# A change to a kernel

A Trainium2 kernel in raw Bass. Each change is traced through the code before it is run; then its result is given, and at the end why.

## The inputs

From the reference program:

~~~python
kernel_name = 'mk_seq_postln_d1_jaxref_r8_02c4b4'
_drawn_inputs = setup_inputs
def setup_inputs(seed: int=0):
    np.random.seed(seed)
    _w = jnp.asarray
    def _L0_attn_setup():
        import jax, jax.numpy as jnp
        import numpy as np
        DIM = 128
        HEADS = 16
        DIM_HEAD = DIM // HEADS
        LATENT = DIM // 4
        SCALE = DIM_HEAD ** (-0.5)
        key = jax.random.key(seed)
        ks = jax.random.split(key, 8)
        B, S = (2, 256)
        init = lambda k, shape, fan_in: jax.random.normal(k, shape, jnp.float32) * fan_in ** (-0.5)
        return {'x': jax.random.normal(ks[0], (B, S, DIM), jnp.float32), 'Wq': init(ks[1], (DIM, DIM), DIM), 'bq': jnp.zeros((DIM,), jnp.float32), 'Wl': init(ks[2], (DIM, LATENT), DIM), 'bl': jnp.zeros((LATENT,), jnp.float32), 'Wk': init(ks[3], (LATENT, DIM), LATENT), 'bk': jnp.zeros((DIM,), jnp.float32), 'Wv': init(ks[4], (LATENT, DIM), LATENT), 'bv': jnp.zeros((DIM,), jnp.float32), 'Wo': init(ks[5], (DIM, DIM), DIM), 'bo': jnp.zeros((DIM,), jnp.float32)}
    _L0_attn_in = _L0_attn_setup()
    def _L0_ffn_setup():
        import jax, jax.numpy as jnp
        import numpy as np
        B, L, H, E, FF, C = (4, 256, 128, 8, 512, 2)
        key = jax.random.key(seed)
        ks = jax.random.split(key, 6)
        s = 0.02
        return {'x': jax.random.normal(ks[0], (B, L, H), dtype=jnp.float32), 'Wg': jax.random.normal(ks[1], (H, E), dtype=jnp.float32) * s, 'W1': jax.random.normal(ks[2], (E, H, FF), dtype=jnp.float32) * s, 'b1': jnp.zeros((E, FF), dtype=jnp.float32), 'W2': jax.random.normal(ks[3], (E, FF, H), dtype=jnp.float32) * s, 'b2': jnp.zeros((E, H), dtype=jnp.float32)}
    _L0_ffn_in = _L0_ffn_setup()
    _d = {'L0_attn_x': _L0_attn_in['x'], 'L0_attn_Wq': _L0_attn_in['Wq'], 'L0_attn_bq': _L0_attn_in['bq'], 'L0_attn_Wl': _L0_attn_in['Wl'], 'L0_attn_bl': _L0_attn_in['bl'], 'L0_attn_Wk': _L0_attn_in['Wk'], 'L0_attn_bk': _L0_attn_in['bk'], 'L0_attn_Wv': _L0_attn_in['Wv'], 'L0_attn_bv': _L0_attn_in['bv'], 'L0_attn_Wo': _L0_attn_in['Wo'], 'L0_attn_bo': _L0_attn_in['bo'], 'L0_ffn_Wg': _L0_ffn_in['Wg'], 'L0_ffn_W1': _L0_ffn_in['W1'], 'L0_ffn_b1': _L0_ffn_in['b1'], 'L0_ffn_W2': _L0_ffn_in['W2'], 'L0_ffn_b2': _L0_ffn_in['b2']}
    _x0 = _d['L0_attn_x']
    _d['L0_attn_x'] = jax.random.normal(jax.random.fold_in(jax.random.key(seed), 1), (16, 256, 128), dtype=_x0.dtype)
    del _x0
    return _d
def setup_inputs(seed=0):
    import zlib
    import numpy as np
    out = dict(_drawn_inputs(seed))
    spreads = {'L0_attn_bq': (0.0, 0.436),
     'L0_attn_bl': (0.0, 0.1),
     'L0_attn_bk': (0.0, 0.8),
     'L0_attn_bv': (0.0, 0.1),
     'L0_attn_bo': (0.0, 0.1),
     'L0_ffn_b1': (0.0, 0.427),
     'L0_ffn_b2': (0.0, 0.1)}
    factors = {}
    for name, (base, spread) in spreads.items():
        noise = np.random.default_rng([zlib.crc32(name.encode()), seed]).standard_normal(out[name].shape)
        drawn = base * np.exp(spread * noise) if base else spread * noise
        out[name] = jnp.asarray(drawn.astype(out[name].dtype))
    for name, factor in factors.items():
        out[name] = (out[name] * factor).astype(out[name].dtype)
    return out
~~~

## The kernel

This version passes the check below. Parts that the changes do not touch are left out, as marked.

~~~python
from contextlib import ExitStack
import concourse.bass as bass
from concourse import mybir
P = 128
ALU = mybir.AluOpType
ACT = mybir.ActivationFunctionType
AX = mybir.AxisListType.X
F32 = mybir.dt.float32
F32R = mybir.dt.float32r
BF16 = mybir.dt.bfloat16
F16 = mybir.dt.float16
I32 = mybir.dt.int32
U32 = mybir.dt.uint32
BATCHES, SEQ, D = 16, 256, 128
HEADS, DH, LATENT = 16, 8, 32
EXPERTS, FF = 8, 512
TOKENS = BATCHES * SEQ
CAPACITY = TOKENS * 2 // EXPERTS
TILES = TOKENS // P
PAIRS = BATCHES // 2
NPART = TILES * EXPERTS
SCALE = DH ** -0.5
EPS = 1e-5
NR = NG = 4
TERMS = 3
GATED = D + EXPERTS
CHUNKS = CAPACITY // P
SEARCH_STEPS = 12
FBLK = FF // P
HOT_PARTS = 8
ID_BASE = TOKENS // 2
PREP_AT = {0: "latent", 1: "q", 2: "k", 11: "v"}
TURN_AT = {12: "xT"}
MAX_AT = {3: "max3", 6: "max0", 10: "max1", 13: "max2"}
TAIL_AT = {5: "norm", 7: "oT", 9: "y", 14: "xcT", 15: "logits"}
BANK = {"first_xT": 0, "latent": 0, "q": 1, "k": 0, "max3": 1, "norm": 1, "max0": 0, "oT": 1, "y": 1, "max1": 0,
        "v": 1, "xT": 1, "max2": 0, "xcT": 1, "logits": 0}
READS = {"k": "latent", "v": "latent", "oT": "norm", "y": "oT", "logits": "xcT"}
OFFSET, SLOT = [0, DH + 1, 2 * (DH + 1), 0], [0, 0, 0, 1]
FIRST_BANK = [k % 3 for k in range(HEADS - 1)] + [1]
FIRST_AGO = [next(a for a in range(1, 5) if FIRST_BANK[(k - a) % HEADS] == FIRST_BANK[k]) for k in range(HEADS)]
def half_jobs(prep, turn, nxt, tail):
    jobs = {}
    if prep:
        jobs.update(PREP_AT)
    if turn:
        jobs.update(TURN_AT)
    jobs.update({s: j for s, j in MAX_AT.items() if nxt or j == "max3"})
    if tail:
        jobs.update(TAIL_AT)
    return sorted(jobs.items())
def uses(jobs):
    return [sum(BANK[j] == bank for j in jobs) for bank in range(2)]
PROLOGUE = ["first_xT", "latent", "q", "k", "v", "xT", "max0", "max1", "max2"]
FIRST = [half_jobs(True, False, True, False), half_jobs(False, True, True, True)]
MIDDLE = [half_jobs(True, False, True, True), half_jobs(False, True, True, True)]
LAST_BUT_ONE = [half_jobs(True, False, True, True), half_jobs(False, False, True, True)]
LAST = [half_jobs(False, False, True, True), half_jobs(False, False, False, True)]
N_FIRST, N_MIDDLE, N_LAST_BUT_ONE, N_LAST = (
    uses([j for h in body for _, j in h]) for body in (FIRST, MIDDLE, LAST_BUT_ONE, LAST))
BASE_FIRST = uses(PROLOGUE)
BASE_MIDDLE = [b + n for b, n in zip(BASE_FIRST, N_FIRST)]
BASE_LAST_BUT_ONE = [b + (PAIRS - 3) * n for b, n in zip(BASE_MIDDLE, N_MIDDLE)]
BASE_LAST = [b + n for b, n in zip(BASE_LAST_BUT_ONE, N_LAST_BUT_ONE)]
BASE_END = [b + n for b, n in zip(BASE_LAST, N_LAST)]
def numbers(jobs, base):
    base, out = list(base), {}
    for job in jobs:
        out[job] = base[BANK[job]]
        base[BANK[job]] = base[BANK[job]] + 1
    return out
# ... lines 72 to 84 left out
        before = uses([j for _, j in body[0]]) if side else [0, 0]
# ... lines 86 to 88 left out
        self.after = (side + 1) % 2
        self.after_pair = n + side
class Count:
    def __init__(self):
        self.value = 0
    def next(self):
        self.value += 1
        return self.value
def passed(engine, waits):
    engine.sem_inc(waits, 1)
def run_pairs(engine, body):
    for side in range(2):
        body(Half(0, side))
    with engine.Fori(1, PAIRS - 2) as n:
        for side in range(2):
            body(Half(n, side))
    for n in (PAIRS - 2, PAIRS - 1):
        for side in range(2):
            body(Half(n, side))
def post_ln_layer(nc, x, Wq, bq, Wl, bl, Wk, bk, Wv, bv, Wo, bo, Wg, W1, b1, W2, b2, out):
    with ExitStack() as ctx:
        def sb(name, shape, dt=F32):
            return ctx.enter_context(nc.sbuf_tensor(name, shape, dt))
        def psum(name, shape):
            return ctx.enter_context(nc.psum_tensor(name, shape, F32))
        def sem(name):
            return ctx.enter_context(nc.semaphore(name))
        q_split = nc.dram_tensor("q_split", [PAIRS, NR, TERMS, DH, NG, 2, SEQ], F32, kind="Internal").ap()
        k_split = nc.dram_tensor("k_split", [PAIRS, NR, TERMS, DH, NG, 2, SEQ], F32, kind="Internal").ap()
        x1_table = nc.dram_tensor("x1_table", [TOKENS, GATED], F32, kind="Internal").ap()
        summed = nc.dram_tensor("summed", [TOKENS, D], F32, kind="Internal").ap()
        banks = psum("banks", [P, 8, 512])
        ps_first, ps_job = banks[:, 0:3], banks[:, 3:5]
        ps_second = banks[:, 5:7]
        ps_pv = banks[:, 7].rearrange("p (r i) -> p r i", r=2)
        ps_up, ps_turn = banks[:, 0:4], banks[:, 4]
        ps_a = ps_job[:, 0]
        ident = sb("ident", [P, P])
# ... lines 127 to 154 left out
        probs = sb("probs", [P, 8, 2 * SEQ])
# ... lines 156 to 182 left out
        shift_ones, indices_set, linked_step = sem("shift_ones"), sem("indices_set"), sem("linked_step")
# ... lines 184 to 196 left out
        same_e, same_eb = sb("same_e", [P, P]), sb("same_eb", [P, P], BF16)
        before_b = sb("before_b", [P, P], BF16)
        upper_b, ones_b = sb("upper_b", [P, P], BF16), sb("ones_b", [P, P], BF16)
        gt, ge = sb("gt", [P, TILES, EXPERTS], BF16), sb("ge", [P, TILES, EXPERTS], BF16)
        tie, sel = sb("tie", [P, TILES, EXPERTS], BF16), sb("sel", [P, TILES, EXPERTS], BF16)
        gt_sum, gt_all = sb("gt_sum", [P, EXPERTS], BF16), sb("gt_all", [P, EXPERTS])
        tile_sum = sb("tile_sum", [P, 2, 2], BF16)
        rank = sb("rank", [P, TILES, EXPERTS])
        off_slot, slot = sb("off_slot", [P, NPART]), sb("slot", [P, NPART], I32)
        slot_a, slot_b = sb("slot_a", [P, NPART], I32), sb("slot_b", [P, NPART], I32)
        iota32_i, iota32 = sb("iota32_i", [P, 32], I32), sb("iota32", [P, 32])
        token_i, token_id = sb("token_i", [P, TILES], I32), sb("token_id", [P, TILES])
        hot_a = probs[:].bitcast(F16).rearrange("p a b -> p (a b)").rearrange("p (t e s) -> p t e s", t=TILES, e=EXPERTS)
        hT = sb("hT", [P, 2, FBLK, 512])
        hot_b = hT[:].bitcast(F16).rearrange("p a b c -> p (a b c)").rearrange("p (t e s) -> p t e s", t=TILES, e=EXPERTS)
        picked, index = sb("picked", [P, 2, 32]), sb("index", [P, EXPERTS, CHUNKS], U32)
        hits = hT[:, 0, 0:3, 0:P].bitcast(BF16)
        from_index, to_index = sb("from_index", [P, 2, CHUNKS], U32), sb("to_index", [P, 2, CHUNKS], U32)
        w1_buf, w2_buf = sb("w1_buf", [P, 2, FF]), sb("w2_buf", [P, 2, FBLK, D])
        taken = sb("taken", [P, 2, CHUNKS, GATED])
        gates = sb("gates", [P, 2, CHUNKS])
        takenT = kq_full
        y_sum = sb("y_sum", [P, 2, 4, D])
        y_out = v_ones[:].rearrange("p s j h c -> p (s j h c)").rearrange("p (s k d) -> p s k d", s=2, k=CHUNKS)
        f_stats, f_mv = sb("f_stats", [P, TILES, 6]), sb("f_mv", [P, TILES, 2])
        f_sd, f_rstd, f_bias = sb("f_sd", [P, TILES]), sb("f_rstd", [P, TILES]), sb("f_bias", [P, TILES])
        var_rooted, rstd_made, lg_made = sem("var_rooted"), sem("rstd_made"), sem("lg_made")
        tensor_step, vector_step = sem("tensor_step"), sem("vector_step")
        counted, totalled, found = sem("counted"), sem("totalled"), sem("found")
        hot_a_made, hot_b_made, hot_id_made = sem("hot_a_made"), sem("hot_b_made"), sem("hot_id_made")
        rows_scaled, gates_made, table_out = sem("rows_scaled"), sem("gates_made"), sem("table_out")
        sum_out = sem("sum_out")
        w_in = [sem(f"w_in{i}") for i in range(2)]
        from_set, to_set, gates_kept = sem("from_set"), sem("to_set"), sem("gates_kept")
        taken_in = [sem(f"taken_in{i}") for i in range(4)]
        turned, turned_copied = sem("turned"), sem("turned_copied")
        up_full, gelu_done = sem("up_full"), sem("gelu_done")
        down_full, y_summed, y_made = sem("down_full"), sem("y_summed"), sem("y_made")
        added = [sem(f"added{i}") for i in range(2)]
# ... lines 236 to 238 left out
        block = ctx.enter_context(nc.Block())
        def last_free(engine, job, uses_of):
            number = uses_of[job]
            if not (type(number) is int and number == 0):
                engine.wait_ge(job_free[BANK[job]], number)
        def made(engine, job, uses_of):
            engine.wait_ge(job_full[BANK[job]], uses_of[job] + 1)
        def copied_out(engine, job, uses_of):
            engine.wait_ge(job_free[BANK[job]], uses_of[job] + 1)
# ... lines 248 to 250 left out
        N_WEIGHTS, N_LATE = 8, 5
        QT = TILES // 4
        @block.sync
        def _(sp):
# ... lines 255 to 267 left out
            def store_split(pair):
                for cut, stored, parts, dram in ((k_cut, k_stored, (k_hi, k_lo, k_hi), k_split),
                                                 (q_cut, q_stored, (q_hi, q_hi, q_lo), q_split)):
                    sp.wait_ge(cut, pair + 1)
                    for t, part in enumerate(parts):
                        sp.dma_start(dram[pair, :, t].rearrange("r d g s i -> r (d g s i)"),
                                     part[:].bitcast(F32)).then_inc(stored, 16)
            def load_k(pair, side):
                for r in range(NR):
                    sp.dma_start(k_first[32 * r + DH:32 * r + 32, side].rearrange("p g i -> p (g i)").bitcast(F32),
                                 k_split[pair, r, :, :, :, side].rearrange("t d g i -> (t d) g i")
                                 ).then_inc(k_first_in[side], 16)
            def load_x(pair):
                sp.dma_start(x_pair[:], x_tiled[:, bass.ds(4 * pair, 4)]).then_inc(x_pair_in, 16)
            def load_q(pair, side, r):
                sp.dma_start(q_stack[32 * r + DH:32 * r + 32, side, r].rearrange("p g i -> p (g i)").bitcast(F32),
                             q_split[pair, r, :, :, :, side].rearrange("t d g i -> (t d) g i")).then_inc(q_in[r], 16)
            def load_shift(job, uses_of, side):
                r = int(job[3])
                copied_out(sp, job, uses_of)
                sp.dma_start(q_stack[32 * r:32 * r + 1, side, r].rearrange("p g i -> p (g i)").bitcast(F32),
                             shift_t[:, r, :].bitcast(F32)).then_inc(shift_in[r], 16)
            STORES = 16 * TERMS
# ... lines 291 to 325 left out
            def load_expert(e, side):
                sp.dma_start(w1_buf[:, side], W1[e]).then_inc(w_in[side], 16)
                sp.dma_start(w2_buf[:, side], W2[e].rearrange("(c f) h -> f c h", f=P)).then_inc(w_in[side], 16)
# ... lines 329 to 348 left out
        def _(pool):
# ... lines 350 to 360 left out
            for r in range(NR):
                at = OFFSET[r] + DH
                ins = g.memset(v_ones[:, :, :, NG * r:NG * r + NG, at:at + 1], 1.0)
            ins.then_inc(consts_set, 1)
            def split(uses_of):
                for job, full, hi, lo_, done in (("k", k_full, k_hi, k_lo, k_cut), ("q", q_full, q_hi, q_lo, q_cut)):
                    copied_out(pool, job, uses_of)
                    passed(pool, pool_waits)
                    g.tensor_tensor(lo_[:], full, hi[:].bitcast(F32), ALU.subtract).then_inc(done, 1)
            def copy_v(batch, side):
                passed(pool, pool_waits)
                src = v_stage[:, 2 * side:2 * side + 2].rearrange("p j (h d) -> p j h d", h=HEADS)
                for r in range(NR):
                    heads = slice(NG * r, NG * r + NG)
                    g.tensor_copy(v_ones[:, side, :, heads, OFFSET[r]:OFFSET[r] + DH], src[:, :, heads]).then_inc(v_ready, 1)
            def keep_centred(batch):
                pool.wait_ge(centred, 2 * batch + 2)
                passed(pool, pool_waits)
                g.tensor_copy(xc_all[:, bass.ds(2 * batch, 2)], xc[:]).then_inc(xc_kept, 1)
# ... lines 380 to 382 left out
            g.iota(iota32_i[:], pattern=[[1, 32]], base=0, channel_multiplier=0).then_inc(indices_set, 1)
            g.iota(token_i[:], pattern=[[P, TILES]], base=-ID_BASE, channel_multiplier=1).then_inc(indices_set, 1)
            g.memset(ones_b[:], 1.0).then_inc(indices_set, 1)
            pool.wait_ge(indices_set, 6)
# ... lines 387 to 394 left out
            g.tensor_tensor(rows[:, :, 0:D], rows[:, :, 0:D], bo_all[:].unsqueeze(1).to_broadcast([P, TILES, D]),
                            ALU.add).then_inc(rows_biased, 1)
            def half(h):
                if h.side == 0:
# ... lines 399 to 402 left out
                        split(h.uses)
                elif h.ahead:
                    pool.wait_ge(pv_done, 4 * h.b)
                    copied_out(pool, "v", h.side_0)
                    copy_v(h.b + 1, 0)
                if h.prev:
                    keep_centred(h.b - 1)
            run_pairs(pool, half)
            keep_centred(BATCHES - 1)
            for q in range(HOT_PARTS):
                ts = slice(q * TILES // HOT_PARTS, (q + 1) * TILES // HOT_PARTS)
                pool.wait_ge(hot_b_made, q + 1)
                ids = token_id[:, ts].unsqueeze(2).unsqueeze(3).to_broadcast([P, TILES // HOT_PARTS, EXPERTS, 32])
                g.tensor_tensor(hot_b[:, ts], hot_b[:, ts], ids, ALU.mult).then_inc(hot_id_made, 1)
            pool.wait_ge(found, 1)
            pool.wait_ge(table_out, 16)
            pool.wait_ge(sum_out, 16)
            def gather(n, side, again):
                e = 2 * n + side
                if again:
                    pool.wait_ge(turned, 2 * e - 2)
                    pool.wait_ge(gates_kept, e - 1)
                    passed(pool, pool_waits)
                g.tensor_copy(from_index[:, side], index[:, bass.ds(e, 1)].rearrange("p o c -> p (o c)")).then_inc(from_set, 1)
                pool.wait_ge(from_set, e + 1)
                passed(pool, pool_waits)
                for c in range(CHUNKS):
                    g.indirect_dma_start(taken[:, side, c], None, x1_table,
                                         bass.IndirectOffsetOnAxis(ap=from_index[:, side, c:c + 1], axis=0)
                                         ).then_inc(taken_in[2 * side + c // 4], 16)
            def scatter(n, side, first=False):
                e = 2 * n + side
                if not (type(n) is int and n == 0):
                    pool.wait_ge(added[side], 16 * CHUNKS * n)
                    passed(pool, pool_waits)
                g.tensor_copy(to_index[:, side], index[:, bass.ds(e, 1)].rearrange("p o c -> p (o c)")).then_inc(to_set, 1)
                pool.wait_ge(to_set, e + 1)
                if not first:
                    before = 16 * CHUNKS * (n if side == 0 else n + 1)
                    pool.wait_ge(added[1 - side], before)
                for c in range(CHUNKS):
                    pool.wait_ge(y_made, 8 * e + c + 1)
                    passed(pool, pool_waits)
                    g.indirect_dma_start(summed, bass.IndirectOffsetOnAxis(ap=to_index[:, side, c:c + 1], axis=0),
                                         y_out[:, side, c], None, compute_op=ALU.add).then_inc(added[side], 16)
            gather(0, 0, False)
            gather(0, 1, False)
            for side in range(2):
                gather(1, side, True)
                scatter(0, side, first=(side == 0))
            with pool.Fori(2, EXPERTS // 2) as n:
                for side in range(2):
                    gather(n, side, True)
                    scatter(n - 1, side)
            for side in range(2):
                scatter(EXPERTS // 2 - 1, side)
        @block.scalar
        def _(act):
            s = nc.scalar
            act.wait_ge(weights_in, 16 * N_WEIGHTS)
            act.dma_start(rows[:, :, 0:D], x_tiled).then_inc(rows_in, 16)
            def evacuate(job, uses_of):
                if job not in ("first_xT", "xT", "latent", "k", "q", "v", "oT", "xcT"):
# ... lines 466 to 480 left out
                else:
                    ins = s.copy(xcT[:], bank[:, 0:SEQ])
                ins.then_inc(job_free[BANK[job]], 1)
            def keep_k(pair, side):
                act.wait_ge(k_first_in[side], 64 * (pair + 1))
                s.activation(k_second[:, side], k_first[:, side], ACT.Identity,
                             bias=shift_rows[:, 0:1]).then_inc(k_kept, 1)
            act.wait_ge(consts_set, 3)
            s.activation(warm[:], eps_col[:, 0:1], ACT.Exp).then_inc(warmed, 1)
            act.wait_ge(bias_out, 1)
            act.wait_ge(shift_ones, 1 + NR)
            in_prologue = numbers(PROLOGUE, [0, 0])
            for job in PROLOGUE:
                evacuate(job, in_prologue)
            keep_k(0, 0)
            def half(h):
                for k in range(HEADS):
                    r, gg = divmod(k, NG)
                    head = 16 * h.b + k
                    if k in h.jobs:
                        job = h.jobs[k]
                        if job in ("k", "q"):
                            act.wait_ge(k_cut if job == "k" else q_cut, h.n + 1)
                            act.wait_ge(k_stored if job == "k" else q_stored, 16 * TERMS * (h.n + 1))
                        if job == "v":
                            act.wait_ge(v_ready, NR * (h.b + 2))
                        evacuate(job, h.uses)
                    act.wait_ge(second_full, head + 1)
                    if gg == 0 and (h.prev or r >= 2):
                        act.wait_ge(pv_done, 4 * h.b + r - 1)
                    s.activation(probs[:, 4 * (r % 2) + gg], ps_second[:, k % 2], ACT.Exp,
                                 scale=SCALE).then_inc(exp_done, 1)
                    if k == 5 and h.nxt:
                        keep_k(h.after_pair, h.after)
                    if k == 15:
                        act.wait_ge(pv_done, 4 * h.b + 3)
                        if h.prev:
                            made(act, "norm", h.uses)
# ... lines 519 to 522 left out
            evacuate("xcT", at_end)
            act.wait_ge(var_kept, BATCHES)
            s.activation(rstd[:], var_all[:], ACT.Sqrt, bias=eps_col[:, 0:1]).then_inc(var_rooted, 1)
            act.wait_ge(rstd_made, 1)
            act.wait_ge(xc_kept, BATCHES)
            with act.Fori(0, TILES) as t:
                s.activation(rows[:, bass.ds(t, 1), 0:D].rearrange("p o d -> p (o d)"),
                             xc_all[:, bass.ds(t, 1)].rearrange("p o d -> p (o d)"),
                             ACT.Copy, scale=rstd[:, bass.ds(t, 1)]).then_inc(rows_scaled, 1)
            act.wait_ge(lg_made, 1)
            s.activation(rows[:, :, D:GATED], lg[:], ACT.Sigmoid).then_inc(gates_made, 1)
            act.wait_ge(b1_out, 1)
            def gelu(n, blk):
                for f in range(FBLK):
                    act.wait_ge(up_full, 16 * n + 4 * blk + f + 1)
                    if f == 0 and not (type(n) is int and blk < 2):
                        act.wait_ge(down_full, 4 * n + blk - 1)
                    passed(act, act_waits)
                    s.activation(hT[:, blk % 2, f], ps_up[:, f], ACT.Gelu,
                                 bias=b1_cols[:, bass.ds(FBLK * (2 * n + blk // 2) + f, 1)]).then_inc(gelu_done, 1)
            for blk in range(4):
# ... lines 544 to 547 left out
            def normalise(q):
                act.wait_ge(f_biased, q + 1)
                for t in range(QT * q, QT * (q + 1)):
                    s.activation(xc_all[:, t], xc_all[:, t], ACT.Identity, scale=f_rstd[:, t:t + 1],
                                 bias=f_bias[:, t:t + 1]).then_inc(f_done, 1)
            for q in range(4):
                act.wait_ge(f_averaged, QT * (q + 1))
                s.activation(f_sd[:, q * QT:(q + 1) * QT].unsqueeze(2), f_mv[:, q * QT:(q + 1) * QT, 1:2], ACT.Sqrt,
                             bias=eps_col[:, 0:1]).then_inc(f_rooted, 1)
# ... lines 557 to 560 left out
        def _(pe):
# ... lines 562 to 568 left out
            mm.then_inc(bias_made, 1)
            def run_job(job, uses_of, batch, tail_batch=None):
                last_free(pe, job, uses_of)
                if job in READS:
# ... lines 573 to 627 left out
            def pv(batch, side, r):
                for j in range(2):
                    for gg in range(NG):
                        mm = t_.matmul(ps_pv[32 * gg:32 * gg + 32, SLOT[r]], v_ones[:, side, j, NR * r + gg],
                                       probs[:, 4 * (r % 2) + gg, j * SEQ:(j + 1) * SEQ],
                                       start=(j == 0 and r in (0, 3)), stop=(j == 1 and r in (2, 3)),
                                       tile_position=(0, 32 * gg), skip_group_check=True)
                mm.then_inc(pv_done, 1)
# ... lines 636 to 690 left out
            t_.transpose(ps_second[:, 0, 0:EXPERTS * FBLK], b1_rows[:],
                         ident[0:EXPERTS * FBLK, 0:EXPERTS * FBLK]).then_inc(tensor_step, 1)
            pe.wait_ge(lg_made, 1)
            for i in range(2):
                mm = t_.transpose(ps_a[:, i * P:(i + 1) * P], lg[:, 16 * i:16 * i + 16].rearrange("p t e -> p (t e)"), ident[:])
            mm.then_inc(tensor_step, 1)
            pe.wait_ge(vector_step, stepped.next())
            t_.transpose(ps_pv[0:1, 0, 0:P], abs_col[:], ident[:]).then_inc(tensor_step, 1)
            pe.wait_ge(vector_step, stepped.next())
            t_.matmul(ps_a[:, 0:1], ones[0:1, :], bound[:], start=True, stop=True).then_inc(tensor_step, 1)
            for n in range(SEARCH_STEPS):
                pe.wait_ge(counted, 3 * n + 3)
                t_.matmul(ps_pv[:, 0, 0:3], same_eb[:], counts[:], start=True, stop=True).then_inc(totalled, 1)
            pe.wait_ge(vector_step, stepped.next())
            t_.matmul(ps_a[:, 0:2 * EXPERTS], ones[:], lo_hi[:].rearrange("p a e -> p (a e)"), start=True,
                      stop=True).then_inc(tensor_step, 1)
            pe.wait_ge(vector_step, stepped.next())
            t_.matmul(ps_pv[:, 0, 0:EXPERTS], ones_b[:], gt_sum[:], start=True, stop=True).then_inc(tensor_step, 1)
            def prefix(mask, which):
                flat = mask[:].rearrange("p t e -> p (t e)")
                for i in range(2):
                    mm = t_.matmul(ps_pv[:, 1, i:i + 1], flat[:, i * P:(i + 1) * P], ones_b[:, 0:1], start=True, stop=True)
                mm.then_inc(tensor_step, 1)
                pe.wait_ge(vector_step, stepped.next())
                t_.matmul(ps_a[:, 0:NPART], upper_b[:], flat, start=True, stop=False, skip_group_check=True)
                first = tile_sum[:, which, 0:1].to_broadcast([P, P])
                second = tile_sum[:, which, 1:2].to_broadcast([P, P])
                t_.matmul(ps_a[:, 0:P], first, before_b[:], start=False, stop=False, skip_group_check=True)
                t_.matmul(ps_a[:, P:2 * P], first, same_eb[:], start=False, stop=False, skip_group_check=True)
                t_.matmul(ps_a[:, P:2 * P], second, before_b[:], start=False, stop=True,
                          skip_group_check=True).then_inc(tensor_step, 1)
            pe.wait_ge(vector_step, stepped.next())
            prefix(tie, 0)
            pe.wait_ge(vector_step, stepped.next())
            prefix(sel, 1)
            for t in range(TILES):
                if t % (TILES // HOT_PARTS) == 0:
                    pe.wait_ge(hot_a_made, t // (TILES // HOT_PARTS) + 1)
                    pe.wait_ge(hot_id_made, t // (TILES // HOT_PARTS) + 1)
                for q in range(2):
                    mm = t_.matmul(ps_second[:, q, 0:P], hot_a[:, t, 4 * q:4 * q + 4].rearrange("p e s -> p (e s)"),
                                   hot_b[:, t, 4 * q:4 * q + 4].rearrange("p e s -> p (e s)"),
                                   start=(t == 0), stop=(t == TILES - 1))
            mm.then_inc(tensor_step, 1)
            pe.wait_ge(vector_step, stepped.next())
            for e in range(4):
                for k in range(4):
                    mm = t_.matmul(ps_a[32 * k:32 * k + 32, 2 * CHUNKS * e:2 * CHUNKS * (e + 1)].rearrange("p (q c) -> p q c", q=2),
                                   ident[:, 32 * e:32 * e + 32], picked[:, :, CHUNKS * k:CHUNKS * (k + 1)],
                                   start=True, stop=True, tile_position=(0, 32 * k), skip_group_check=True)
            mm.then_inc(tensor_step, 1)
            def turn(n, blk):
                side, hb = divmod(blk, 2)
                pe.wait_ge(taken_in[blk], 64 * (n + 1))
                if not (type(n) is int and n == 0 and blk == 0):
                    pe.wait_ge(turned_copied, 4 * n + blk)
                for c in range(4):
                    mm = t_.transpose(ps_turn[:, c * P:(c + 1) * P], taken[:, side, 4 * hb + c, 0:D], ident[:])
                mm.then_inc(turned, 1)
            def up(n, blk, fs):
                side = blk // 2
                if fs[0] == 0:
                    if blk % 2 == 0:
                        pe.wait_ge(w_in[side], 32 * (n + 1))
                    pe.wait_ge(turned_copied, 4 * n + blk + 1)
                for f in fs:
                    if not (type(n) is int and n == 0 and blk == 0):
                        pe.wait_ge(gelu_done, 16 * n + 4 * blk + f - 3)
                    t_.matmul(ps_up[:, f], w1_buf[:, side, f * P:(f + 1) * P], takenT[:, blk % 2],
                              start=True, stop=True).then_inc(up_full, 1)
            def down(n, blk, early):
                side = blk // 2
                pe.wait_ge(gelu_done, 16 * n + 4 * blk + 4)
                if not early:
                    pe.wait_ge(y_summed, 4 * n + blk - 1)
                for c in range(4):
                    for f in range(FBLK):
                        mm = t_.matmul(ps_second[:, blk % 2, c * P:(c + 1) * P], hT[:, blk % 2, f, c * P:(c + 1) * P],
                                       w2_buf[:, side, f], start=(f == 0), stop=(f == FBLK - 1))
                mm.then_inc(down_full, 1)
            pe.wait_ge(found, 1)
            def four_blocks(n, begin):
                turn(n, 0)
                if not begin:
                    down(n - 1, 3, False)
                up(n, 0, (0, 1))
                for blk in range(1, 4):
                    turn(n, blk)
                    up(n, blk - 1, (2, 3))
                    up(n, blk, (0,))
                    down(n, blk - 1, begin and blk < 3)
                    up(n, blk, (1,))
                up(n, 3, (2, 3))
# ... lines 784 to 788 left out
        def _(dve):
# ... lines 790 to 803 left out
            def take_maxima(batch, k):
                r, gg = divmod(k, NG)
                dve.wait_ge(first_full, 16 * batch + k + 1)
                v.tensor_reduce(row_max[:, r, 2 * gg:2 * gg + 2],
                                ps_first[:, FIRST_BANK[k]].rearrange("p (i j) -> p i j", i=2),
                                AX, ALU.max).then_inc(first_free, 1)
            def evacuate(job, uses_of, batch, tail):
# ... lines 811 to 819 left out
                elif job == "norm":
# ... lines 821 to 826 left out
                    for i in range(2):
                        v.tensor_tensor(o_nat[:, i].rearrange("p (r g d) -> p g r d", r=NR, g=NG)[:, :, 0:3],
                                        raw[:, i, 0, :, 0:end].rearrange("p g (r c) -> p g r c", r=3)[:, :, :, 0:DH],
                                        dens[:, i, :, 0:3].unsqueeze(3).to_broadcast([P, NG, 3, DH]),
                                        ALU.mult).then_inc(o_scaled, 1)
                    ins = v.tensor_tensor(o_nat[:, :, 3 * NG * DH:].rearrange("p i (g d) -> p i g d", g=NG),
                                          raw[:, :, 1, :, 0:DH],
# ... lines 834 to 888 left out
            def half(h):
                for k in range(HEADS):
                    if k in h.jobs:
                        job = h.jobs[k]
                        evacuate(job, h.uses, h.b if job == "max3" else h.b + 1, h.b - 1)
                    if h.nxt:
                        take_maxima(h.b + 1, k)
                    if k in (9, 10, 11) and h.prev:
                        finish(k - 9, h.uses, h.b - 1)
                    if k == 2 and h.prev:
                        dve.wait_ge(pv_done, 4 * h.b)
                        v.tensor_copy(oT_raw[:, 1], ps_pv[:, 1]).then_inc(o_copied, 1)
# ... lines 901 to 933 left out
            v.tensor_scalar(widths[:], quarters[:], bound_col[:, 0:1], None, ALU.mult).then_inc(linked_step, 1)
            dve.wait_ge(linked_step, linked.next())
            v.tensor_scalar(thr[:], widths[:, 0], bound_col[:, 0:1], None, ALU.subtract).then_inc(linked_step, 1)
            dve.wait_ge(linked_step, linked.next())
            for n in range(SEARCH_STEPS):
                for j in range(3):
# ... lines 940 to 943 left out
                v.tensor_scalar(above[:], ps_pv[:, 0, 0:3], CAPACITY - 0.5, None, ALU.is_ge, ALU.add,
                                accum_out=n_above[:]).then_inc(linked_step, 1)
                dve.wait_ge(linked_step, linked.next())
                v.scalar_tensor_tensor(out=thr[:], in0=widths[:, n, 1:2].to_broadcast([P, 4]), scalar=n_above[:, 0:1],
                                       in1=next_thr[:], op0=ALU.mult, op1=ALU.add).then_inc(linked_step, 1)
                dve.wait_ge(linked_step, linked.next())
            v.scalar_tensor_tensor(out=hi_col[:], in0=widths[:, SEARCH_STEPS, 1:2], scalar=4.0, in1=thr[:, 0:1],
                                   op0=ALU.mult, op1=ALU.add).then_inc(linked_step, 1)
            dve.wait_ge(linked_step, linked.next())
            v.tensor_scalar(lo_hi[:, 0], ident[:, 0:EXPERTS], thr[:, 0:1], None, ALU.mult).then_inc(linked_step, 1)
            dve.wait_ge(linked_step, linked.next())
            v.tensor_scalar(lo_hi[:, 1], ident[:, 0:EXPERTS], hi_col[:, 0:1], None, ALU.mult).then_inc(vector_step, 1)
            dve.wait_ge(vector_step, sent.next())
            dve.wait_ge(tensor_step, read.next())
            v.tensor_copy(bounds[:].rearrange("p a e -> p (a e)"), ps_a[:, 0:2 * EXPERTS]).then_inc(linked_step, 1)
            dve.wait_ge(linked_step, linked.next())
            wide = [P, TILES, EXPERTS]
            v.tensor_tensor(gt[:], lg[:], bounds[:, 1].unsqueeze(1).to_broadcast(wide), ALU.is_ge).then_inc(linked_step, 1)
            dve.wait_ge(linked_step, linked.next())
            with nc.allow_low_precision("counts up to 32 are exact in bfloat16"):
                v.tensor_reduce(gt_sum[:], gt[:].rearrange("p t e -> p e t"), AX, ALU.add).then_inc(vector_step, 1)
                dve.wait_ge(vector_step, sent.next())
            v.tensor_tensor(ge[:], lg[:], bounds[:, 0].unsqueeze(1).to_broadcast(wide), ALU.is_ge).then_inc(linked_step, 1)
            dve.wait_ge(linked_step, linked.next())
            dve.wait_ge(tensor_step, read.next())
            v.tensor_copy(gt_all[:], ps_pv[:, 0, 0:EXPERTS]).then_inc(linked_step, 1)
            dve.wait_ge(linked_step, linked.next())
            v.tensor_tensor(tie[:], ge[:], gt[:], ALU.subtract).then_inc(vector_step, 1)
            dve.wait_ge(vector_step, sent.next())
            dve.wait_ge(tensor_step, read.next())
            v.tensor_copy(tile_sum[:, 0], ps_pv[:, 1, 0:2]).then_inc(vector_step, 1)
            dve.wait_ge(vector_step, sent.next())
            dve.wait_ge(tensor_step, read.next())
            ranks = ps_a[:, 0:NPART].rearrange("p (t e) -> p t e", e=EXPERTS)
            v.tensor_tensor(rank[:], ranks, gt_all[:].unsqueeze(1).to_broadcast(wide), ALU.add).then_inc(linked_step, 1)
            dve.wait_ge(linked_step, linked.next())
            v.scalar_tensor_tensor(out=ge[:], in0=rank[:], scalar=CAPACITY - 0.5, in1=tie[:],
                                   op0=ALU.is_lt, op1=ALU.mult).then_inc(linked_step, 1)
            dve.wait_ge(linked_step, linked.next())
            v.tensor_tensor(sel[:], gt[:], ge[:], ALU.add).then_inc(vector_step, 1)
            dve.wait_ge(vector_step, sent.next())
            v.tensor_scalar(off_slot[:], sel[:].rearrange("p t e -> p (t e)"), float(TOKENS), -float(TOKENS),
                            ALU.mult, ALU.add).then_inc(linked_step, 1)
            dve.wait_ge(linked_step, linked.next())
            dve.wait_ge(tensor_step, read.next())
            v.tensor_copy(tile_sum[:, 1], ps_pv[:, 1, 0:2]).then_inc(vector_step, 1)
            dve.wait_ge(vector_step, sent.next())
            dve.wait_ge(tensor_step, read.next())
            v.tensor_tensor(slot[:], ps_a[:, 0:NPART], off_slot[:], ALU.add).then_inc(linked_step, 1)
            dve.wait_ge(linked_step, linked.next())
            v.tensor_scalar(slot_a[:], slot[:], 5, None, ALU.arith_shift_right).then_inc(linked_step, 1)
            dve.wait_ge(linked_step, linked.next())
            v.tensor_scalar(slot_b[:], slot[:], 31, None, ALU.bitwise_and).then_inc(linked_step, 1)
            dve.wait_ge(linked_step, linked.next())
            for q in range(HOT_PARTS):
                ts = slice(q * TILES // HOT_PARTS, (q + 1) * TILES // HOT_PARTS)
                cols = slice(q * NPART // HOT_PARTS, (q + 1) * NPART // HOT_PARTS)
                shape = [P, NPART // HOT_PARTS, 32]
                for hot, part, done in ((hot_b, slot_b, hot_b_made), (hot_a, slot_a, hot_a_made)):
                    v.tensor_tensor(hot[:, ts].rearrange("p t e s -> p (t e) s"), iota32[:].unsqueeze(1).to_broadcast(shape),
                                    part[:, cols].unsqueeze(2).to_broadcast(shape), ALU.is_equal).then_inc(done, 1)
            dve.wait_ge(tensor_step, read.next())
            for e in range(4):
                block = ps_second[32 * e:32 * e + 32, :, 32 * e:32 * e + 32]
                ins = v.tensor_copy(picked[32 * e:32 * e + 32], block)
            ins.then_inc(vector_step, 1)
            dve.wait_ge(vector_step, sent.next())
            dve.wait_ge(tensor_step, read.next())
            v.tensor_scalar(index[:].rearrange("p (q e) c -> p q e c", q=2),
                            ps_a[:, 0:EXPERTS * CHUNKS].rearrange("p (e q c) -> p q e c", e=4, q=2), float(ID_BASE), None,
                            ALU.add).then_inc(found, 1)
            def scales(q):
                part = slice(QT * q, QT * (q + 1))
                dve.wait_ge(f_rooted, q + 1)
                v.reciprocal(f_rstd[:, part], f_sd[:, part]).then_inc(f_inverted, 1)
                dve.wait_ge(f_inverted, q + 1)
                v.scalar_tensor_tensor(out=f_bias[:, part].unsqueeze(2), in0=f_mv[:, part, 0:1], scalar=-1.0,
                                       in1=f_rstd[:, part].unsqueeze(2), op0=ALU.mult, op1=ALU.mult).then_inc(f_biased, 1)
            def copy_turned(n, blk):
                dve.wait_ge(turned, 4 * n + blk + 1)
                v.tensor_copy(takenT[:, blk % 2], ps_turn).then_inc(turned_copied, 1)
                if blk % 2:
                    side = blk // 2
                    e = 2 * n + side
                    if not (type(n) is int and n == 0):
                        dve.wait_ge(y_made, 8 * (e - 2) + 8)
                    v.tensor_copy(gates[:, side].unsqueeze(2), taken[:, side, :, bass.ds(D + e, 1)]).then_inc(gates_kept, 1)
            def gate(n, blk):
                side, hb = divmod(blk, 2)
# ... lines 1033 to 1035 left out
                v.tensor_tensor(y_sum[:, blk % 2], ps_second[:, blk % 2].rearrange("p (c d) -> p c d", c=4), b2_rows,
                                ALU.add).then_inc(y_summed, 1)
                dve.wait_ge(y_summed, 4 * n + blk + 1)
                dve.wait_ge(gates_kept, e + 1)
                if hb == 0 and not (type(n) is int and n == 0):
                    dve.wait_ge(added[side], 16 * CHUNKS * n)
                for c in range(4):
                    ch = 4 * hb + c
                    v.tensor_scalar(y_out[:, side, ch], y_sum[:, blk % 2, c], gates[:, side, ch:ch + 1],
                                    None, ALU.mult).then_inc(y_made, 1)
            for blk in range(4):
                copy_turned(0, blk)
# ... lines 1048 to 1067 left out
_INS = ['L0_attn_x', 'L0_attn_Wq', 'L0_attn_bq', 'L0_attn_Wl', 'L0_attn_bl', 'L0_attn_Wk', 'L0_attn_bk',
        'L0_attn_Wv', 'L0_attn_bv', 'L0_attn_Wo', 'L0_attn_bo', 'L0_ffn_Wg', 'L0_ffn_W1', 'L0_ffn_b1',
        'L0_ffn_W2', 'L0_ffn_b2']
def kernel(**inputs):
# ... lines 1072 to 1077 left out
    for name in _INS:
        a = _np.ascontiguousarray(inputs[name])
        arrays[f"in_{name}"] = a
        args.append(nc.dram_tensor(f"in_{name}", a.shape, _mybir.dt.from_np(a.dtype), kind="ExternalInput").ap())
    out = nc.dram_tensor("out", (BATCHES, SEQ, D), F32, kind="ExternalOutput").ap()
# ... lines 1083 to 1085 left out
~~~

## The check

Each version is built for the chip and then run in the instruction-level simulator with its race detector on. The run must end, and the outputs must be finite and agree with the reference within bounds. A version can fail by a data race, a semaphore race, a deadlock, NaN or inf, wrong values, a read of memory that it has not written, or a refusal by the build. The simulator fills memory that was never written with NaN and refuses most reads of bytes that still belong to an earlier tile.

## Change 1, to the kernel above

~~~diff
--- before.py
+++ after.py
@@ -27,7 +27,8 @@
 CHUNKS = CAPACITY // P
 SEARCH_STEPS = 12
 FBLK = FF // P
-HOT_PARTS = 8
+HOT_PARTS = 4
+HOT_TILES = TILES // HOT_PARTS
 ID_BASE = TOKENS // 2
 PREP_AT = {0: "latent", 1: "q", 2: "k", 11: "v"}
 TURN_AT = {12: "xT"}
@@ -203,12 +204,12 @@
         tile_sum = sb("tile_sum", [P, 2, 2], BF16)
         rank = sb("rank", [P, TILES, EXPERTS])
         off_slot, slot = sb("off_slot", [P, NPART]), sb("slot", [P, NPART], I32)
-        slot_a, slot_b = sb("slot_a", [P, NPART], I32), sb("slot_b", [P, NPART], I32)
+        slot_a, slot_b = sb("slot_a", [P, 2, TILES * 4], I32), sb("slot_b", [P, 2, TILES * 4], I32)
         iota32_i, iota32 = sb("iota32_i", [P, 32], I32), sb("iota32", [P, 32])
         token_i, token_id = sb("token_i", [P, TILES], I32), sb("token_id", [P, TILES])
-        hot_a = probs[:].bitcast(F16).rearrange("p a b -> p (a b)").rearrange("p (t e s) -> p t e s", t=TILES, e=EXPERTS)
+        hot_a = probs[:].bitcast(F16).rearrange("p a b -> p (a b)").rearrange("p (q t e s) -> p q t e s", q=2, t=TILES, e=4)
         hT = sb("hT", [P, 2, FBLK, 512])
-        hot_b = hT[:].bitcast(F16).rearrange("p a b c -> p (a b c)").rearrange("p (t e s) -> p t e s", t=TILES, e=EXPERTS)
+        hot_b = hT[:].bitcast(F16).rearrange("p a b c -> p (a b c)").rearrange("p (q t e s) -> p q t e s", q=2, t=TILES, e=4)
         picked, index = sb("picked", [P, 2, 32]), sb("index", [P, EXPERTS, CHUNKS], U32)
         hits = hT[:, 0, 0:3, 0:P].bitcast(BF16)
         from_index, to_index = sb("from_index", [P, 2, CHUNKS], U32), sb("to_index", [P, 2, CHUNKS], U32)
@@ -409,11 +410,11 @@
                     keep_centred(h.b - 1)
             run_pairs(pool, half)
             keep_centred(BATCHES - 1)
-            for q in range(HOT_PARTS):
-                ts = slice(q * TILES // HOT_PARTS, (q + 1) * TILES // HOT_PARTS)
-                pool.wait_ge(hot_b_made, q + 1)
-                ids = token_id[:, ts].unsqueeze(2).unsqueeze(3).to_broadcast([P, TILES // HOT_PARTS, EXPERTS, 32])
-                g.tensor_tensor(hot_b[:, ts], hot_b[:, ts], ids, ALU.mult).then_inc(hot_id_made, 1)
+            for part in range(HOT_PARTS):
+                ts = slice(part * HOT_TILES, (part + 1) * HOT_TILES)
+                pool.wait_ge(hot_b_made, part + 1)
+                ids = token_id[:, ts].unsqueeze(2).unsqueeze(3).to_broadcast([P, HOT_TILES, 4, 32])
+                g.tensor_tensor(hot_b[:, 0, ts], hot_b[:, 0, ts], ids, ALU.mult).then_inc(hot_id_made, 1)
             pool.wait_ge(found, 1)
             pool.wait_ge(table_out, 16)
             pool.wait_ge(sum_out, 16)
@@ -450,6 +451,7 @@
             for side in range(2):
                 gather(1, side, True)
                 scatter(0, side, first=(side == 0))
+            pool.wait_ge(found, 2)
             with pool.Fori(2, EXPERTS // 2) as n:
                 for side in range(2):
                     gather(n, side, True)
@@ -531,6 +533,12 @@
                              ACT.Copy, scale=rstd[:, bass.ds(t, 1)]).then_inc(rows_scaled, 1)
             act.wait_ge(lg_made, 1)
             s.activation(rows[:, :, D:GATED], lg[:], ACT.Sigmoid).then_inc(gates_made, 1)
+            for part in range(HOT_PARTS):
+                act.wait_ge(hot_b_made, HOT_PARTS + part + 1)
+                for t in range(part * HOT_TILES, (part + 1) * HOT_TILES):
+                    flat = hot_b[:, 1, t].rearrange("p e s -> p (e s)")
+                    ins = s.activation(flat, flat, ACT.Copy, scale=token_id[:, t:t + 1])
+                ins.then_inc(hot_id_made, 1)
             act.wait_ge(b1_out, 1)
             def gelu(n, blk):
                 for f in range(FBLK):
@@ -723,22 +731,21 @@
             prefix(tie, 0)
             pe.wait_ge(vector_step, stepped.next())
             prefix(sel, 1)
-            for t in range(TILES):
-                if t % (TILES // HOT_PARTS) == 0:
-                    pe.wait_ge(hot_a_made, t // (TILES // HOT_PARTS) + 1)
-                    pe.wait_ge(hot_id_made, t // (TILES // HOT_PARTS) + 1)
-                for q in range(2):
-                    mm = t_.matmul(ps_second[:, q, 0:P], hot_a[:, t, 4 * q:4 * q + 4].rearrange("p e s -> p (e s)"),
-                                   hot_b[:, t, 4 * q:4 * q + 4].rearrange("p e s -> p (e s)"),
-                                   start=(t == 0), stop=(t == TILES - 1))
-            mm.then_inc(tensor_step, 1)
-            pe.wait_ge(vector_step, stepped.next())
-            for e in range(4):
-                for k in range(4):
-                    mm = t_.matmul(ps_a[32 * k:32 * k + 32, 2 * CHUNKS * e:2 * CHUNKS * (e + 1)].rearrange("p (q c) -> p q c", q=2),
-                                   ident[:, 32 * e:32 * e + 32], picked[:, :, CHUNKS * k:CHUNKS * (k + 1)],
-                                   start=True, stop=True, tile_position=(0, 32 * k), skip_group_check=True)
-            mm.then_inc(tensor_step, 1)
+            for q in range(2):
+                for t in range(TILES):
+                    if t % HOT_TILES == 0:
+                        pe.wait_ge(hot_a_made, HOT_PARTS * q + t // HOT_TILES + 1)
+                        pe.wait_ge(hot_id_made, HOT_PARTS * q + t // HOT_TILES + 1)
+                    mm = t_.matmul(ps_second[:, q, 0:P], hot_a[:, q, t].rearrange("p e s -> p (e s)"),
+                                   hot_b[:, q, t].rearrange("p e s -> p (e s)"), start=(t == 0), stop=(t == TILES - 1))
+                mm.then_inc(tensor_step, 1)
+                pe.wait_ge(vector_step, stepped.next())
+                for e in range(4):
+                    for k in range(4):
+                        mm = t_.matmul(ps_a[32 * k:32 * k + 32, CHUNKS * e:CHUNKS * (e + 1)],
+                                       ident[:, 32 * e:32 * e + 32], picked[:, q, CHUNKS * k:CHUNKS * (k + 1)],
+                                       start=True, stop=True, tile_position=(0, 32 * k), skip_group_check=True)
+                mm.then_inc(tensor_step, 1)
             def turn(n, blk):
                 side, hb = divmod(blk, 2)
                 pe.wait_ge(taken_in[blk], 64 * (n + 1))
@@ -768,7 +775,7 @@
                         mm = t_.matmul(ps_second[:, blk % 2, c * P:(c + 1) * P], hT[:, blk % 2, f, c * P:(c + 1) * P],
                                        w2_buf[:, side, f], start=(f == 0), stop=(f == FBLK - 1))
                 mm.then_inc(down_full, 1)
-            pe.wait_ge(found, 1)
+            pe.wait_ge(found, 2)
             def four_blocks(n, begin):
                 turn(n, 0)
                 if not begin:
@@ -991,27 +998,40 @@
             dve.wait_ge(tensor_step, read.next())
             v.tensor_tensor(slot[:], ps_a[:, 0:NPART], off_slot[:], ALU.add).then_inc(linked_step, 1)
             dve.wait_ge(linked_step, linked.next())
-            v.tensor_scalar(slot_a[:], slot[:], 5, None, ALU.arith_shift_right).then_inc(linked_step, 1)
-            dve.wait_ge(linked_step, linked.next())
-            v.tensor_scalar(slot_b[:], slot[:], 31, None, ALU.bitwise_and).then_inc(linked_step, 1)
-            dve.wait_ge(linked_step, linked.next())
-            for q in range(HOT_PARTS):
-                ts = slice(q * TILES // HOT_PARTS, (q + 1) * TILES // HOT_PARTS)
-                cols = slice(q * NPART // HOT_PARTS, (q + 1) * NPART // HOT_PARTS)
-                shape = [P, NPART // HOT_PARTS, 32]
-                for hot, part, done in ((hot_b, slot_b, hot_b_made), (hot_a, slot_a, hot_a_made)):
-                    v.tensor_tensor(hot[:, ts].rearrange("p t e s -> p (t e) s"), iota32[:].unsqueeze(1).to_broadcast(shape),
-                                    part[:, cols].unsqueeze(2).to_broadcast(shape), ALU.is_equal).then_inc(done, 1)
-            dve.wait_ge(tensor_step, read.next())
-            for e in range(4):
-                block = ps_second[32 * e:32 * e + 32, :, 32 * e:32 * e + 32]
-                ins = v.tensor_copy(picked[32 * e:32 * e + 32], block)
-            ins.then_inc(vector_step, 1)
-            dve.wait_ge(vector_step, sent.next())
-            dve.wait_ge(tensor_step, read.next())
-            v.tensor_scalar(index[:].rearrange("p (q e) c -> p q e c", q=2),
-                            ps_a[:, 0:EXPERTS * CHUNKS].rearrange("p (e q c) -> p q e c", e=4, q=2), float(ID_BASE), None,
-                            ALU.add).then_inc(found, 1)
+            by_half = slot[:].rearrange("p (t q e) -> p t q e", q=2, e=4)
+            v.tensor_scalar(slot_a[:].rearrange("p q (t e) -> p t q e", e=4), by_half, 5, None,
+                            ALU.arith_shift_right).then_inc(linked_step, 1)
+            v.tensor_scalar(slot_b[:].rearrange("p q (t e) -> p t q e", e=4), by_half, 31, None,
+                            ALU.bitwise_and).then_inc(linked_step, 1)
+            linked.next()
+            dve.wait_ge(linked_step, linked.next())
+            def one_hot(q, part):
+                cols = slice(part * HOT_TILES * 4, (part + 1) * HOT_TILES * 4)
+                shape = [P, HOT_TILES * 4, 32]
+                for hot, bits, done in ((hot_b, slot_b, hot_b_made), (hot_a, slot_a, hot_a_made)):
+                    v.tensor_tensor(hot[:, q].rearrange("p t e s -> p (t e) s")[:, cols],
+                                    iota32[:].unsqueeze(1).to_broadcast(shape),
+                                    bits[:, q, cols].unsqueeze(2).to_broadcast(shape), ALU.is_equal).then_inc(done, 1)
+            def pick(q):
+                dve.wait_ge(tensor_step, read.next())
+                for e in range(4):
+                    ins = v.tensor_copy(picked[32 * e:32 * e + 32, q], ps_second[32 * e:32 * e + 32, q, 32 * e:32 * e + 32])
+                ins.then_inc(vector_step, 1)
+                dve.wait_ge(vector_step, sent.next())
+            def number(q):
+                dve.wait_ge(tensor_step, read.next())
+                v.tensor_scalar(index[:, 4 * q:4 * q + 4].rearrange("p e c -> p (e c)"), ps_a[:, 0:4 * CHUNKS],
+                                float(ID_BASE), None, ALU.add).then_inc(found, 1)
+            for part in range(HOT_PARTS):
+                one_hot(0, part)
+            one_hot(1, 0)
+            pick(0)
+            one_hot(1, 1)
+            number(0)
+            for part in range(2, HOT_PARTS):
+                one_hot(1, part)
+            pick(1)
+            number(1)
             def scales(q):
                 part = slice(QT * q, QT * (q + 1))
                 dve.wait_ge(f_rooted, q + 1)
~~~

### Trace

1. Hunks in order.
- Constants: `HOT_PARTS` 8 to 4, new `HOT_TILES` = 32 // 4 = 8.
- Buffers: `slot_a`, `slot_b` become [P, 2, 128]. `hot_a` (over `probs`) and `hot_b` (over `hT`) are viewed as (q t e s).
- Pool: four multiplies on `hot_b[:, 0, ts]`, each incrementing `hot_id_made`. A `found` 2 wait is added before the `Fori`.
- Scalar: new loop over `hot_b[:, 1, t]`, scale from `token_id`, four increments of `hot_id_made`.
- Tensor: the matmul loop becomes q outer, t inner. `ps_second[:, q]` is bank 5 or 6, `ps_a` is bank 3. `tensor_step` and `vector_step` are used once per q. `found` 2 is waited for before `four_blocks`.
- Vector: shifts write by half, then `one_hot`, `pick` and `number` are interleaved, touching `picked`, `index` and `found`.

2. Do the shapes fit? `probs` holds 8 x 512 fp32 = 4096 words = 8192 fp16, and 2 x 32 x 4 x 32 = 8192. `hT` holds 2 x 4 x 512 = 4096 words, the same. `slot_a` holds 2 x 128 = 256 = `NPART`. `by_half` is p t q e = 32, 2, 4, and the output view has the same order. `cols` in `one_hot` is 32 wide per part, 8 tiles x 4 experts, matching tiles 8*part to 8*part+7. Shapes agree.

3. Are both shifts ordered before their readers? Each increments `linked_step`. The bare `linked.next()` skips one number, and the wait takes the second, which needs both increments. Both read `slot`, covered by the preceding wait, and write different buffers. This closes.

4. Are the PE and Vector handshakes balanced? The tensor engine increments `tensor_step` for q=0 sums, q=0 index, q=1 sums, q=1 index. Vector takes `read.next()` in `pick(0)`, `number(0)`, `pick(1)`, `number(1)`. Each `pick` increments `vector_step` once, and the tensor engine takes one `stepped.next()` per q. Four against four and two against two, so the numbers match.

5. Can the q=1 work hit a bank being read? While Vector reads bank 5 in `pick(0)`, the tensor engine waits on `vector_step`. During `number(0)` on bank 3 the tensor engine writes bank 6 only. Its next bank 3 write follows `pick(1)`, issued after `number(0)` on the Vector queue, which the Trainium skill's PSUM page calls strict FIFO. `pick(1)` also carries its increment on an engine instruction. Up-projection writes bank 3 after `pe.wait_ge(found, 2)`. No conflict appears.

6. Does the index layout hold? For q, `ps_a` column 8e+c at partition 32k+s takes `picked[32e+s, q, 8k+c]`. `number` copies columns 8e+c to `index[:, 4q+e, c]`. The gathers for n=0 and n=1 use experts 0 to 3, available at `found` 1. Expert 4 is first gathered at n=2, after `pool.wait_ge(found, 2)`. Scatter for expert 4 is later still. This closes.

7. Is the new Scalar operand legal and written? The input and output are fp16 in SBUF, and the scale is a [P,1] fp32 column, like the existing `scale=rstd[...]`. Ids run from -2048 to 2047, exact in fp16. The write of `token_id` is in left-out lines. If Pool makes it after `indices_set`, Scalar's earlier `act.wait_ge(xc_kept, BATCHES)` follows it through Pool's later copies. The printed lines raise no fault here.

8. Does the last Scalar increment cover all eight tiles? It sits on the last activation of each part. Scalar is strict FIFO, with an increment on completion of an engine instruction. The gelu writes of `hT` come after `up_full`, thus after `found` 2, when all one-hot matmuls are done. This closes.

9. Can `hot_id_made` be trusted to name its producer? Pool runs `pool.wait_ge(hot_b_made, part + 1)` for parts 0 to 3, four increments. Scalar runs `act.wait_ge(hot_b_made, HOT_PARTS + part + 1)`, so 5, 6, 7, 8, four more increments of the same semaphore. The tensor engine waits for 1, 2, 3, 4 in q=0 and 5 to 8 in q=1. The intended reading is 1 to 4 from Pool, then 5 to 8 from Scalar.

10. What would order Scalar's first increment after Pool's fourth? Vector issues `one_hot(0, 0)` to `one_hot(0, 3)` and then `one_hot(1, 0)` with no wait between them. Therefore `hot_b_made` reaches 5 without any dependence on Pool. Scalar then needs only that value and its own earlier work. `pick(0)`, which does depend on Pool's four parts through `tensor_step`, comes after `one_hot(1, 0)`. Nothing puts Pool's part 3 before Scalar's part 0.

11. Take a schedule: Vector has made five `hot_b` parts, Pool has finished parts 0 to 2 and is multiplying part 3. Scalar finishes tiles 0 to 7 of q=1, and the semaphore goes 3 to 4. The tensor engine's wait for 4 at t=24, q=0 passes, and it reads `hot_b[:, 0, 24]` while Pool still rewrites it. Ids may then be missing from the sums. An even slower Pool would let Scalar's increment satisfy wait 1, 2 or 3.

12. Is it perhaps closed by timing? Pool's part is 8 x 4 x 32 = 1024 elements with two inputs, about 2.2 us at the Trainium skill's 2.6 cycles per element. Scalar needs eight activations of 128 elements after value 5, which itself comes two Vector operations after value 4. Pool likely finishes first in the usual timing, so values may come out right. That is a duration, not an order. A detector that looks for increments from two engines that can meet the same wait would see it.

13. Later parts: Scalar's part 1 waits for `hot_b_made` 6, from `one_hot(1, 1)`, which follows `pick(0)` and its tensor wait. If the q=0 waits were sound, those increments would be ordered. Scalar's first increment races with Pool's, and that alone spoils waits 1 to 4.

14. Could anything hang? Vector reaches `one_hot(1, 0)` unconditionally, Pool and Scalar need only Vector, and the counts total 8. No cycle is seen.

15. Ranking: the shared `hot_id_made`, incremented by Pool and Scalar with no order between them, is a semaphore race present in the dependence graph on every schedule. The read of `hot_b[:, 0, 24:32]` during Pool's write is its consequence and only possible on some timings, wrong values after that. Everything else closes. The forecast is a semaphore race at the tensor engine's q=0 waits.

Verdict before the run: it fails with a semaphore race (chance of passing: 8 in 100).

### Result

The version failed with a semaphore race.

~~~text
SemaphoreRace: Activation (I-1768) increments semaphore 162:hot_id_made from 4 to 5 and is not ordered after PE (I-3818)'s wait for it >= 1, which can be met by Pool (I-620) (incremented it to 1) and also by this update: on hardware the wait may pass after either.
~~~

## Trying a fix

Step 10 found it: Activation (I-1768) makes semaphore 162 `hot_id_made` go 4 to 5, unordered with Pool (I-620), whose increment to 1 PE (I-3818) awaits. Scalar must start after Pool's fourth increment; one wait supplies that without a new semaphore. No other printed semaphore shows this slip.

~~~diff
--- before.py
+++ after.py
@@ -534,4 +534,5 @@
             act.wait_ge(lg_made, 1)
             s.activation(rows[:, :, D:GATED], lg[:], ACT.Sigmoid).then_inc(gates_made, 1)
+            act.wait_ge(hot_id_made, HOT_PARTS)
             for part in range(HOT_PARTS):
                 act.wait_ge(hot_b_made, HOT_PARTS + part + 1)
~~~

Only Pool can bring `hot_id_made` to 4, so Scalar's increments to 5 through 8 now follow every increment that the q=0 waits count. Pool needs only `hot_b_made` 1 to 4, which Vector issues unconditionally, so the added wait closes no cycle. It also places Scalar's read of `token_id` after Pool's reads. The remaining risk is a hidden fault in the half-by-half buffers or in left-out lines that use `found`. Chance of passing: 88 in 100.

The patched version passed the check.

The run confirms that the added wait closes the race, although the patched version was not run on a chip. It adds more order than needed: "Scalar must start after Pool's fourth increment" is too strong, since the activations touch other bytes and only increments of a shared semaphore need that order. Scalar's part 0 loses its overlap with Pool. Moving `one_hot(1, 0)` after `pick(0)` would also mend it.

## Why change 1 failed

With increments of 1 and `>=` waits, as here, an increment that a wait did not count is safe only when ordered after the wait or after the increments that it counted; the message reports the first order missing, and step 10 shows that the second is missing too. Before the change, Pool alone incremented the semaphore. The result on a chip could be wrong: the Trainium skill's architecture overview says engines run in parallel and synchronise only through semaphores, so a slow Pool would let PE read `hot_b[:, 0, ts]` before the multiply ends (not run).

The trace in hindsight. The forecast was right, and step 10 decided it. Step 1 is false in one clause: `tensor_step` is not used once per q but incremented twice per q, after the sums and after the index matmuls, as step 4 counts; `vector_step` is used once. The forecast does not rest on it.

The result agrees with step 12's guess about timing for this simulated run only: the semaphore stood at 4 when Scalar's first increment came. Step 11's early read at t=24 remains not run. The patched version excludes it, because Scalar cannot increment before Pool's fourth multiply has completed. Step 7 rested on left-out lines for the write of `token_id`; the patched version's pass raises no objection to it.

To carry over. When a change splits work between two engines that increment one counting semaphore, check, for each wait meant for the first engine's increments, that the second engine's first increment is ordered after that wait or after the increments that it counts; otherwise add that order, or give each producer its own semaphore and restart the wait numbers.
